# A change to a kernel

A Trainium2 kernel in raw Bass. Each change is traced through the code before it is run; then its result is given, and at the end why.

## The inputs

From the reference program:

~~~python
kernel_name = 'mk_recurrent_d2_jaxref_r8_dc5f8d'
~~~

The reference program's inputs, by name, type and shape:

~~~text
L0_attn_x: float32 [2, 1024, 128]
L0_attn_WQ: float32 [128, 128]
L0_attn_WK: float32 [128, 128]
L0_attn_WV: float32 [128, 128]
L0_attn_WO: float32 [128, 128]
L0_ffn_gate: float32 [128, 8]
L0_ffn_experts_w1: float32 [8, 128, 512]
L0_ffn_experts_w2: float32 [8, 512, 128]
L0_ffn_experts_w3: float32 [8, 128, 512]
L1_attn_W_omega: float32 [128, 128]
L1_attn_b_omega: float32 [128]
L1_attn_log_scale: float32 [128]
L1_attn_ln_gamma: float32 [512]
L1_attn_ln_beta: float32 [512]
L1_attn_W1: float32 [256, 512]
L1_attn_b1: float32 [256]
L1_attn_W2: float32 [128, 256]
L1_attn_b2: float32 [128]
L1_ffn_router_w: float32 [128, 8]
L1_ffn_w0_kernel: float32 [8, 128, 688]
L1_ffn_w1_kernel: float32 [8, 128, 688]
L1_ffn_wo_kernel: float32 [8, 688, 128]
~~~

## The kernel

This version passes the check below. Parts that the changes do not touch are left out, as marked.

~~~python
from contextlib import ExitStack
import numpy as np
import concourse.bass as bass
from concourse import mybir
ALU = mybir.AluOpType
ACT = mybir.ActivationFunctionType
F32 = mybir.dt.float32
BF16 = mybir.dt.bfloat16
I32 = mybir.dt.int32
I16 = mybir.dt.int16
AX_X = mybir.AxisListType.X
P = 128
B, S, D = 2, 1024, 128
T = B * S
NT = T // P
H, DK = 16, 8
HG = 4
NG = B * (H // HG)
QT = S // P
E = 8
# ... lines 21 to 26 left out
G1, C1 = 8, 64
SLOTS1 = E * G1 * C1
# ... lines 29 to 35 left out
BIG = 3.0e38
EPS = 1e-5
W_META, ID_META = D, D + 1
SCALE = float(DK) ** -0.5
# ... lines 40 to 48 left out
HALF_PI = float(np.float32(np.pi / 2))
# ... lines 50 to 73 left out
CHOICE_STEPS = 13
POSITION_STEPS = 22
SPREAD_BANK = (1, 3, 0, 2)
SCATTER_AT, SCATTER_EVERY = 3 * EXP_UNITS + 20, 3
# ... lines 78 to 84 stand in the diff
    steps, due = [], []
    def count(step):
        steps.append(step)
        for d in due:
# ... lines 89 to 101 left out
def routing_step(k, pair):
    turn, rest = divmod(EXP_UNITS * (k - 1) + pair, 2)
# ... lines 104 to 110 left out
def all_plans():
# ... lines 112 to 126 left out
    for k in range(NG + 1):
        plan = []
        pair = 0
        for r in range(NS):
            exps = exp_steps(r) if k < NG else []
            for i, step in enumerate(exps):
# ... lines 133 to 135 left out
                plan += routing_step(k, pair)
# ... lines 137 to 139 left out
                if k == 0 and pair % 4 == 3 and pair < 16:
                    plan.append(("logits", pair // 4))
                pair += 1
# ... lines 143 to 164 left out
def build(nc, x, WQ, WK, WV, WO, gate, w1, w2, w3, WomT, b_om, log_scale, gamma, beta, W1T, b1, W2T, b2,
# ... lines 166 to 174 left out
    with ExitStack() as ctx:
# ... lines 176 to 183 left out
        ones_d = sb("ones_d", [P, P])
# ... lines 185 to 194 left out
        rt = sb("rt", [P, 11, NT, E])
# ... lines 196 to 202 left out
        AW, MW = 101 * 256, 66 * 256
        arena = sb("arena", [P, AW + MW])
        def region(at, words, dt=F32):
            a = arena[:, at:at + words]
            return a if dt is F32 else a.bitcast(dt)
# ... lines 208 to 213 left out
        spread_w = region(23808, HG * KR, BF16).rearrange("p (w j r) -> p w j r", w=2, j=HG)
        V = region(20480, NT * H * 9).rearrange("p (n h d) -> p n h d", n=NT, h=H)
        OT = region(22784, 1024)
        mrow = region(23808, 1024, BF16).rearrange("p (s t) -> p s t", s=2)
# ... lines 218 to 225 stand in the diff
        wo_sb = region(AW + 16384, P)
        A2 = AW
        w1_sb = region(A2, 4096)
        w3_sb = region(A2 + 4096, 4096)
# ... lines 230 to 237 left out
        assert o + 1024 <= AW + MW
# ... lines 239 to 244 left out
        pscale = region(A2 + 2048, 1024)
# ... lines 246 to 248 left out
        W1g = region(12416, 1024).rearrange("p (c o) -> p c o", c=4)
# ... lines 250 to 256 left out
        XT1 = region(A2 + 12288, E * 512).rearrange("p (e g c) -> p e g c", e=E, g=G1)
        oh = region(18112, 8 * 512).rearrange("p (n c) -> p n c", n=8)
        iota = region(25280, 512)
        dest = region(25792, E * 4, I32)
        assert 25792 + E * 4 <= AW
        sums = shared[:, 0:1024].rearrange("p (a t) -> p a t", a=2)
        vecs = sb("vecs", [P, 16])
# ... lines 264 to 269 left out
        banks = ctx.enter_context(nc.psum_tensor("banks", [P, 8, 512], F32))
        psE = banks[:, 0:4, :].rearrange("p (s a) c -> p s (a c)", s=2)
        psM = banks[:, 4:6, :]
        psO = banks[:, 6:8, :].rearrange("p a c -> p (a c)")
# ... lines 274 to 277 left out
        names = """sum_ps sum_sb ld_const bc_done rows_in half_ready sqrt0_in sqrt0_out ld_spread stacked_done sel_ps sel_a sel_d ld_proj ld_moe0 ld_posr ld_L1 pads_in pads1_in xn_ready xT_ps xT_sb proj_ps
            p1_done rem_done v_ps v_sb ld_gate lg_ps lg_sb selb_ready pre_ps pre_sb routed
            m_ready m_free e_ready e_free pv_done o_evac turned mp_ready mrow_ready
            aT_ps aT_sb s_ps s_done rows_ready scattered blkpos_ready a_ps a_sb g_ps u_ps
            sg_done hid_done w1_now w3_now y_ps y_done f_done gated ew_free om_ps om_done
# ... lines 283 to 289 stand in the diff
        qk_store = [sem(f"qk_store{i}") for i in range(B)]
        slot_in = [sem(f"slot_in{i}") for i in range(3)]
        xb_in = [sem(f"xb_in{i}") for i in range(XB0)]
# ... lines 293 to 301 left out
            def link(ins):
                count[0] += 1
                ins.then_inc(Z[name], 1)
                eng.wait_ge(Z[name], count[0])
            return link
        def over_tiles(a):
            return a.unsqueeze(1).to_broadcast([P, NT, E])
        def over_experts(a):
            return a.unsqueeze(2).to_broadcast([P, NT, E])
        @block.sync
        def _(sp):
# ... lines 313 to 327 left out
            sp.wait_ge(Z["gate_zero"], 1)
# ... lines 329 to 367 left out
            def load_results():
# ... lines 369 to 372 left out
                    tiles = slice(8 * c, 8 * c + 8)
                    sp.dma_start(ya[:, tiles, :], ys[0][c * S:(c + 1) * S, :].rearrange("(n p) d -> p n d", p=P)).then_inc(ld_y[c], 16)
                    sp.dma_start(yb[:, tiles, :], ys[0][T + c * S:T + (c + 1) * S, :].rearrange("(n p) d -> p n d", p=P)).then_inc(ld_y[c], 16)
# ... lines 376 to 381 stand in the diff
                    sp.wait_ge(Z["rows_in"], 16 * 9)
                for half in range(2):
                    sp.wait_ge(Z["mrow_ready"], 2 * g + half + 1)
# ... lines 385 to 401 left out
                    sp.dma_start(dest1[0:SLOTS1, :].rearrange("(p j) o -> p (j o)", p=P), ids[:, 2 * NT:4 * NT]).then_inc(Z["pads1_in"], 16)
                elif g == 5:
                    sp.dma_start(ys[1][0:2 * T, :], pad_rows[0:2 * T, 0:D]).then_inc(Z["pads1_in"], 16)
# ... lines 405 to 415 stand in the diff
            sp.dma_start(iota, bass.AP(pos_rows.tensor, 2 * S, [[0, P], [1, 512]])).then_inc(Z["ld_L1"], 16)
            sp.dma_start(W2T_sb, W2T.rearrange("(c p) o -> p c o", p=P)).then_inc(Z["ld_L1"], 16)
            sp.dma_start(b2_sb, bass.AP(b2.tensor, 0, [[0, P], [1, D]])).then_inc(Z["ld_L1"], 16)
            def load_expert(e):
                s = e % 2
                if e >= 2:
                    sp.wait_ge(Z["g1_ps"], HT * (e - 1))
# ... lines 423 to 431 left out
            for e in range(E):
                load_expert(e)
                if e == 3:
                    sp.wait_ge(Z["scattered"], 16 * 4 * NT)
                    sp.dma_start(dest, dest1[0:SLOTS1, :].rearrange("(p j) o -> p (j o)", p=P)).then_inc(Z["dest_in"], 16)
# ... lines 437 to 447 left out
        def _(pool):
            pool.memset(V, 1.0).then_inc(Z["v_ones"], 1)
            pool.memset(mpart[:, :, :], -BIG).then_inc(Z["mem_set"], 1)
# ... lines 451 to 457 left out
            def scatter_destinations():
                for a in range(2):
                    pool.wait_ge(Z["routed"], 2 + a)
                    for n in range(NT):
                        if NT * a + n >= 4:
                            pool.wait_ge(Z["hid1_done"], (2 * (NT * a + n) - 4) // 3)
# ... lines 464 to 483 left out
            pool.wait_ge(Z["disp_ps"], G1)
            for s in range(2):
                ins = pool.memset(hT1[0:P - TW, s, 5, :], 0.0)
            ins.then_inc(Z["tail_zero"], 1)
            scatter_destinations()
            pool.wait_ge(Z["dest_in"], 16)
            for e in range(E):
                pool.wait_ge(Z["y1_done"], e + 1)
# ... lines 492 to 496 left out
        def _(act):
# ... lines 498 to 509 left out
            def across_copy(c):
                act.wait_ge(Z["xT_ps"], c + 1)
                act.copy(xnT[:, 512 * c:512 * c + 512], psM[:, 0, :]).then_inc(Z["xT_sb"], 1)
            across_copy(0)
            for c in range(4):
# ... lines 515 to 526 left out
                act.copy(V[:, 4 * c:4 * c + 4, :, 0:DK],
                         psM[:, 1, :].rearrange("p (n h d) -> p n h d", n=4, h=H)).then_inc(Z["v_sb"], 1)
# ... lines 529 to 533 left out
            act.activation(rs[:, 3, 0:2], rstd[:, 1, 0:2], ACT.Exp)
# ... lines 535 to 576 left out
            for k in range(NG + 1):
                for step in PLANS[k]:
                    if step[0] == "exp":
# ... lines 580 to 585 left out
                        act.activation(Pr[:, r % 4, heads[0]:heads[-1] + 1, 0:n],
                                       ring_e[e % 3][:, 0:len(heads) * n].rearrange("p (j c) -> p j c", j=len(heads)), ACT.Exp,
                                       scale=SCALE).then_inc(Z["e_free"], 1)
                        e += 1
                    elif step[0] == "counts":
                        act.wait_ge(Z["gates_d"], 1)
                        act.activation(rs[:, 3, :], rs[:, 2, :], ACT.Exp).then_inc(Z["gates_exp"], 1)
# ... lines 593 to 595 left out
                        if g >= 1:
                            act.wait_ge(Z["turned"], 2 * (g - 1) + half + 1)
                        act.copy(OT[:, 512 * half:512 * half + 512], O).then_inc(Z["o_evac"], 1)
                    elif step[0] == "experts0":
# ... lines 600 to 615 stand in the diff
                act.copy(xnT[:, 512 * c:512 * c + 512], psM[:, c % 2, :]).then_inc(Z["xT_sb"], 1)
            act.wait_ge(Z["gates_d"], 2)
            act.activation(rt[:, 1, :, :], rt[:, 1, :, :], ACT.Exp).then_inc(Z["gates_exp"], 1)
            for g in range(G1):
                act.wait_ge(Z["disp_ps"], g + 1)
                act.copy(XT1[:, :, g, :], psM[:, g % 2, :].rearrange("p (e c) -> p e c", e=E)).then_inc(Z["disp_sb"], 1)
            def gelu1(e, k):
                act.wait_ge(Z["g1_ps"], HT * e + k + 1)
                if not isinstance(e, int) or HT * e + k >= 2:
                    act.wait_ge(Z["hid1_done"], HT * e + k - 1)
                act.activation(act1[HP[k], k % 2, :], psE[0:HS[k][1], k % 2, 0:512],
                               ACT.Gelu_apprx_tanh).then_inc(Z["act1_done"], 1)
            for e in range(E):
                for k in range(HT):
                    gelu1(e, k)
                    if (e, k) == (2, 1):
                        act.wait_ge(Z["phi_ready"], 1)
                        act.activation(sinT, tmpB, ACT.Sin).then_inc(Z["sin_done"], 1)
                        act.activation(tmpA, tmpB, ACT.Abs).then_inc(Z["abs_ready"], 1)
                    elif (e, k) == (3, 1):
                        act.wait_ge(Z["abs_ready"], 1)
                        act.activation(cosT, tmpA, ACT.Sin, bias=vecs[:, 13:14], scale=-1.0).then_inc(Z["trig_done"], 1)
# ... lines 638 to 645 left out
                    elif (e, k) == (7, 1):
                        act.wait_ge(Z["sum_ps"], 1)
                        act.copy(sums[:, 0, :], psO[:, 0:512]).then_inc(Z["sum_sb"], 1)
            act.wait_ge(Z["sum_ps"], 2)
            act.copy(sums[:, 1, :], psO[:, 512:1024]).then_inc(Z["sum_sb"], 1)
            sqrt_of(3)
            for c in range(4):
                act.wait_ge(Z["rb_ps"], c + 1)
                act.copy(cosT[:, 512 * c:512 * c + 512], psO[:, 512 * (c % 2):512 * (c % 2) + 512]).then_inc(Z["rb_sb"], 1)
            for u in range(8):
                c, o = divmod(u, 2)
                act.wait_ge(Z["h1_pre"], u + 1)
                act.activation(h1g[:, o, 512 * c:512 * c + 512], h1g[:, o, 512 * c:512 * c + 512], ACT.Gelu,
                               bias=vecs[:, 14 + o:15 + o]).then_inc(Z["h1_act"], 1)
# ... lines 660 to 663 left out
        def _(dve):
            link = chain(dve, "dve_chain")
            def norm_moments(b):
# ... lines 667 to 673 left out
                dve.tensor_scalar(rstd[:, 0, tiles], mv[:, tiles, 1], EPS, None, ALU.add).then_inc(Z["sqrt_in"], 1)
            def norm_rows(b):
# ... lines 676 to 682 left out
                ins.then_inc(Z["xn1_ready"], 1)
            def root(var, times):
                dve.tensor_scalar(rstd[:, 0, :], var, EPS, None, ALU.add).then_inc(Z["sqrt_in"], 1)
                dve.wait_ge(Z["sqrt_out"], times)
                refine(slice(0, NT))
            def refine(tiles):
# ... lines 689 to 692 left out
                link(dve.tensor_scalar(t, t, -0.5, 1.5, ALU.mult, ALU.add))
# ... lines 694 to 703 left out
            R = [rt[:, i, :, :] for i in range(11)]
            r_ = [rs[:, i, :] for i in range(8)]
            tileS = [C[:, C_DUMP:C_DUMP + NT], C[:, C_DUMP + NT:C_DUMP + 2 * NT]]
            dve.memset(gate_sb[:, :, :], 0.0).then_inc(Z["gate_zero"], 1)
# ... lines 708 to 710 left out
            def moments(b):
# ... lines 712 to 719 left out
                dve.tensor_scalar(rstd[:, 0, tiles], mv[:, tiles, 1], EPS, None, ALU.add).then_inc(Z["sqrt0_in"], 1)
# ... lines 721 to 788 left out
            def choice0():
# ... lines 790 to 793 left out
                yield dve.tensor_tensor(sel_b[:, 0, :, :], R[2], R[3], ALU.add).then_inc(Z["selb_ready"], 1)
                yield dve.tensor_tensor(r_[2], r_[1], r_[0], ALU.subtract).then_inc(Z["gates_d"], 1)
            def positions0():
# ... lines 797 to 830 left out
                yield from picked_steps(r_[6], R[2], R[8])
                yield from picked_steps(r_[7], R[3], R[8])
                dve.tensor_copy(posn[:, 0, :], r_[6])
                yield dve.tensor_copy(posn[:, 1, :], r_[7]).then_inc(Z["routed"], 1)
                c40 = cmp[:, :].rearrange("p (j e) -> p j e", e=E)
                yield begin(dve.tensor_tensor(c40, C[:, C_BLK:C_BLK + NB0].unsqueeze(2).to_broadcast([P, NB0, E]),
                                              blk_f[:, 1, 0:E].unsqueeze(1).to_broadcast([P, NB0, E]), ALU.is_ge))
                after()
                yield begin(dve.tensor_reduce(blk_f[:, 3, :], c40, AX_X, ALU.add))
# ... lines 840 to 884 left out
            def combine(sem_, value, c):
                tiles = slice(8 * c, 8 * c + 8)
                dve.wait_ge(sem_, value)
                dve.tensor_tensor(ya[:, tiles, :], ya[:, tiles, :], yb[:, tiles, :], ALU.add).then_inc(Z["f_done"], 1)
            def finish(layer, c):
# ... lines 890 to 892 left out
                return dve.tensor_tensor(x1[:, tiles, :], x1[:, tiles, :], ya[:, tiles, :], ALU.add)
            choice, positions = choice0(), positions0()
            unit = 0
            dve.wait_ge(Z["mem_set"], 2)
            def unit_ready():
                dve.wait_ge(Z["m_ready"], unit + 1)
                return ring_m[unit % 4]
            for k in range(-1, NG + 1):
                for step in PLANS[k]:
                    if step[0] == "p1":
                        _, g, heads, i, half = step
                        n = min(512, (i + 1) * P - 512 * half)
                        ps = unit_ready()
                        part = mpart[:, :, :].rearrange("p (j i) h -> p j i h", j=HG)[:, heads[0]:heads[-1] + 1, i, half]
# ... lines 907 to 913 stand in the diff
                        ins.then_inc(Z["m_free"], 1)
                        unit += 1
                    elif step[0] == "logits":
                        c = step[1]
                        ps = unit_ready()
                        dve.tensor_copy(rt[:, 0, 4 * c:4 * c + 4, :], ps[:, 0:4 * E].rearrange("p (n e) -> p n e", e=E)).then_inc(Z["lg_sb"], 1)
                        dve.wait_ge(Z["lg_sb"], c + 1)
                        dve.sem_inc(Z["m_free"], 1)
                        unit += 1
# ... lines 923 to 926 left out
                    elif step[0] == "counts":
                        ps = unit_ready()
                        dve.tensor_copy(R[5], ps[:, 0:128].rearrange("p (n e) -> p n e", e=E))
                        dve.tensor_copy(R[6], ps[:, 256:384].rearrange("p (n e) -> p n e", e=E)).then_inc(Z["pre_sb"], 1)
                        dve.wait_ge(Z["pre_sb"], 1)
                        dve.sem_inc(Z["m_free"], 1)
                        unit += 1
                    elif step[0] == "negmax":
# ... lines 935 to 938 left out
                        dve.wait_ge(Z["m_free"], unit)
# ... lines 940 to 944 left out
                    elif step[0] == "maxrow":
                        _, g, half = step
                        ps = unit_ready()
                        if g >= 2:
                            dve.wait_ge(mrow_in[half], 64 * (g - 1))
                        dve.tensor_copy(mrow[:, g % 2, 512 * half:512 * half + 512], ps).then_inc(Z["mrow_ready"], 1)
                        dve.wait_ge(Z["mrow_ready"], 2 * g + half + 1)
                        dve.sem_inc(Z["m_free"], 1)
                        unit += 1
                    elif step[0] == "turn":
                        _, g, half = step
                        b, hq = divmod(g, H // HG)
                        ps = unit_ready().rearrange("p (n j c) -> p n j c", n=4, j=HG)
                        dve.wait_ge(Z["m_free"], unit)
                        link(dve.reciprocal(rc[:, :, :], ps[:, :, :, DK]))
                        n0 = QT * b + 4 * half
                        dve.tensor_tensor(attn[:, n0:n0 + 4, 32 * hq:32 * hq + 32].rearrange("p n (j d) -> p n j d", j=HG),
                                          ps[:, :, :, 0:DK], rc[:, :, :].unsqueeze(3).to_broadcast([P, 4, HG, DK]),
                                          ALU.mult).then_inc(Z["m_free"], 1)
                        unit += 1
# ... lines 965 to 968 left out
                    elif step[0] == "attn_turn":
                        c = step[1]
                        dve.tensor_copy(attnT0[:, 512 * c:512 * c + 512], unit_ready()).then_inc(Z["aT0_sb"], 1)
                        dve.wait_ge(Z["aT0_sb"], c + 1)
                        dve.sem_inc(Z["m_free"], 1)
                        unit += 1
                    elif step[0] == "attn_out":
                        c = step[1]
                        dve.tensor_copy(s_sb[:, 4 * c:4 * c + 4, :], unit_ready().rearrange("p (n d) -> p n d", d=D)).then_inc(Z["m_free"], 1)
                        unit += 1
                    elif step[0] == "finish":
                        if step[1] == 0:
                            dve.wait_ge(Z["m_free"], unit)
                            dve.wait_ge(Z["ld_posr"], 16)
                        link(finish(0, step[1]))
                    elif step[0] == "norm":
                        (norm_moments, norm_rows)[step[1]](0)
                    elif step[0] == "x_turn":
                        c = step[1]
                        dve.tensor_copy(xnT[:, 512 * c:512 * c + 512], unit_ready()).then_inc(Z["xT0_sb"], 1)
                        dve.wait_ge(Z["xT0_sb"], c + 1)
                        dve.sem_inc(Z["m_free"], 1)
                        unit += 1
                    elif step[0] == "logits1":
                        dve.tensor_copy(R[0][:, 0:QT, :], unit_ready()[:, 0:QT * E].rearrange("p (n e) -> p n e", e=E)).then_inc(Z["m_free"], 1)
                        unit += 1
            assert next(choice, None) is None and next(positions, None) is None
            dve.wait_ge(Z["s_done"], 2)
            for c in range(2, 4):
# ... lines 998 to 1011 stand in the diff
            link(dve.tensor_reduce(r_[0], R[0], AX_X, ALU.max))
            dve.tensor_tensor(R[1], R[0], over_experts(r_[0]), ALU.subtract).then_inc(Z["gates_d"], 1)
            dve.wait_ge(Z["gates_exp"], 2)
            link(dve.tensor_reduce(r_[0], R[1], AX_X, ALU.add))
            link(dve.reciprocal(r_[1], r_[0]))
            link(dve.tensor_tensor(R[0], R[1], over_experts(r_[1]), ALU.mult))
            first_max(R[0], r_[0], R[2], R[4], r_[4])
            link(dve.tensor_tensor(R[4], R[2], R[0], ALU.mult))
            link(dve.tensor_tensor(R[1], R[0], R[4], ALU.subtract))
            first_max(R[1], r_[1], R[3], R[4], r_[4])
            dve.tensor_copy(sel_b[:, 0, :, :], R[2])
            dve.tensor_copy(sel_b[:, 1, :, :], R[3]).then_inc(Z["selb_ready"], 1)
# ... lines 1024 to 1059 stand in the diff
                                         pscale[:, 512 * (c % 2):512 * (c % 2) + 512], ALU.add,
                                         ALU.mult).then_inc(Z["om_done"], 1)
            for a in range(2):
                link(dve.tensor_tensor(r_[4], r_[6 + a], r_[2 + a], ALU.subtract))
                link(dve.tensor_scalar(r_[5], r_[6 + a], 0.0, None, ALU.is_gt))
                link(dve.scalar_tensor_tensor(r_[2 + a], r_[2 + a], 32.0, C[:, C_GRP:C_GRP + NT], ALU.mult, ALU.add))
                link(dve.scalar_tensor_tensor(r_[2 + a], r_[4], 1.0 / 16.0, r_[2 + a], ALU.mult, ALU.add))
                link(dve.tensor_tensor(r_[2 + a], r_[2 + a], tileS[a], ALU.subtract))
                link(dve.tensor_tensor(r_[2 + a], r_[2 + a], r_[5], ALU.mult))
                link(dve.tensor_tensor(r_[2 + a], r_[2 + a], tileS[a], ALU.add))
                dve.tensor_copy(posn[:, a, :], r_[2 + a]).then_inc(Z["routed"], 1)
            def summed_half(c, t, b):
                cols = slice(S * b, S * b + S)
                link(dve.tensor_tensor_scan(t[:, cols], ones_f[:, 0:1].to_broadcast([P, S]), ctxT[:, c, cols], 0.0, ALU.mult, ALU.add))
            def averaged(t):
                tv = t.rearrange("p (b t) -> p b t", b=B)
                link(dve.tensor_tensor(tv, tv, rpos.unsqueeze(1).to_broadcast([P, B, S]), ALU.mult))
            def phase_half(b):
                cols = slice(S * b, S * b + S)
                dve.wait_ge(Z["om_done"], 4)
                link(dve.tensor_tensor_scan(tmpB[:, cols], ones_f[:, 0:1].to_broadcast([P, S]), tmpA[:, cols], 0.0, ALU.mult, ALU.add))
            def phase_less(w):
                link(dve.scalar_tensor_tensor(tmpB, tmpA, -w, tmpB, ALU.mult, ALU.add))
            def first_layer_centred():
                dve.wait_ge(Z["wg_ps"], 1)
                for c in range(4):
                    ins = dve.tensor_tensor(W1g[:, c, :], W1g[:, c, :], psO[:, 512:768], ALU.subtract)
                ins.then_inc(Z["wg_done"], 1)
            def recurrence(e, k):
# ... lines 1089 to 1092 left out
                elif (e, k) == (0, 5):
                    link(dve.tensor_scalar(tmpA, tmpB, 1.0 / TWO_PI, ROUND, ALU.mult, ALU.add))
# ... lines 1095 to 1103 left out
                elif (e, k) == (2, 3):
                    dve.wait_ge(Z["sin_done"], 1)
# ... lines 1106 to 1127 left out
                elif (e, k) == (5, 3):
                    dve.tensor_tensor(ctxT[:, 2, :], ctxT[:, 2, :], tmpB, ALU.add).then_inc(Z["ctx_ready"], 1)
                elif (e, k) == (5, 5):
                    dve.tensor_tensor(ctxT[:, 3, :], ctxT[:, 3, :], tmpA, ALU.subtract).then_inc(Z["ctx_ready"], 1)
                elif (e, k) == (6, 1):
                    link(dve.tensor_tensor(s_sb, xn, b2_sb.unsqueeze(1).to_broadcast([P, NT, D]), ALU.add))
# ... lines 1134 to 1145 left out
            def hidden1(s, e, k):
                dve.wait_ge(Z["act1_done"], HT * e + k + 1)
                if k < HT - 1:
                    dve.wait_ge(Z["u1_ps"], (HT - 1) * e + k + 1)
# ... lines 1150 to 1152 left out
                dve.tensor_tensor(hT1[HP[k], s, k, :], psE[HP[k], k % 2, at:at + 512], act1[HP[k], k % 2, :],
                                  ALU.mult).then_inc(Z["hid1_done"], 1)
            def result1(e):
# ... lines 1156 to 1158 left out
                dve.tensor_copy(yb1[:, e % 4, :, :], psM[:, e % 2, :].rearrange("p (m d) -> p m d", m=4)).then_inc(Z["y1_done"], 1)
# ... lines 1160 to 1173 left out
            def attended(c):
                dve.wait_ge(Z["h2_ps"], c + 1)
                tiles = slice(4 * c, 4 * c + 4)
                dve.tensor_tensor(s_sb[:, tiles, :], psM[:, c % 2, :].rearrange("p (n d) -> p n d", d=D),
                                  s_sb[:, tiles, :], ALU.add).then_inc(Z["s1_done"], 1)
# ... lines 1179 to 1200 left out
        def _(pe):
# ... lines 1202 to 1228 left out
            def counts(l, n, ps):
# ... lines 1230 to 1232 left out
                pe.matmul(ps[:, 256:256 + n], ones_b, chosen, start=True, stop=True).then_inc(Z["pre_ps"], 1)
# ... lines 1234 to 1299 left out
            unit = 0
            e = 0
            loaded = -1
            def unit_free():
                if unit >= 4:
                    pe.wait_ge(Z["m_free"], unit - 3)
                return ring_m[unit % 4]
            pe.wait_ge(Z["rows_in"], 16 * 9)
            for k in range(-1, NG + 1):
                for step in PLANS[k]:
# ... lines 1310 to 1325 left out
                    elif step[0] == "p1":
# ... lines 1327 to 1333 left out
                        ps = unit_free()
# ... lines 1335 to 1341 left out
                    elif step[0] == "logits":
                        pe.wait_ge(Z["ld_gate"], 32)
                        ps = unit_free()
# ... lines 1345 to 1349 left out
                    elif step[0] == "counts":
                        ps = unit_free()
# ... lines 1352 to 1355 left out
                    elif step[0] == "maxrow":
                        _, g, half = step
                        pe.wait_ge(Z["mp_ready"], 2 * g + half + 1)
                        ps = unit_free()
                        for i in range(4):
                            for j in range(HG):
                                ins = pe.matmul(ps[32 * j:32 * j + 32, P * i:P * i + P],
                                                MP[:, g % 2, j * QT + 4 * half + i, :], ident_b, start=True, stop=True)
                        ins.then_inc(Z["m_ready"], 1)
                        unit += 1
# ... lines 1366 to 1379 left out
                    elif step[0] == "turn":
                        _, g, half = step
                        pe.wait_ge(Z["o_evac"], 2 * g + half + 1)
                        ps = unit_free()
                        for n in range(4):
                            q = P * (4 * half + n)
                            ins = pe.transpose(ps[:, P * n:P * n + P], OT[:, q:q + P], ident)
# ... lines 1387 to 1389 left out
                        unit += 1
                    elif step[0] == "experts0":
                        pe.wait_ge(Z["e_free"], e)
                        pe.wait_ge(Z["m_free"], unit)
                        experts0()
                        pe.wait_ge(Z["y_done"], NB0)
                    elif step[0] == "attn_turn":
                        ps = unit_free()
                        for n in range(4):
                            ins = pe.transpose(ps[:, P * n:P * n + P], attn[:, 4 * step[1] + n, :], ident)
                        ins.then_inc(Z["m_ready"], 1)
                        unit += 1
                    elif step[0] == "attn_out":
                        c = step[1]
                        ps = unit_free()
                        pe.wait_ge(Z["aT0_sb"], c + 1)
                        for n in range(4):
                            q = P * (4 * c + n)
                            ins = pe.matmul(ps[:, P * n:P * n + P], attnT0[:, q:q + P], wo_sb, start=True, stop=True)
                        ins.then_inc(Z["m_ready"], 1)
                        unit += 1
                    elif step[0] == "x_turn":
                        ps = unit_free()
                        pe.wait_ge(Z["xn1_ready"], 1)
                        for n in range(4):
                            ins = across(4 * step[1] + n, ps[:, P * n:P * n + P])
                        ins.then_inc(Z["m_ready"], 1)
                        unit += 1
                    elif step[0] == "logits1":
                        ps = unit_free()
                        pe.wait_ge(Z["xT0_sb"], 2)
                        for n in range(QT):
                            ins = pe.matmul(ps[:, E * n:E * n + E], xnT[:, P * n:P * n + P], gate_sb[:, 1, 0:E], start=True, stop=True)
                        ins.then_inc(Z["m_ready"], 1)
                        unit += 1
            pe.wait_ge(Z["m_free"], unit)
            for c in range(2, 4):
                for n in range(4):
                    ins = pe.transpose(psM[:, c % 2, P * n:P * n + P], attn[:, 4 * c + n, :], ident)
                ins.then_inc(Z["aT_ps"], 1)
            for c in range(2, 4):
                pe.wait_ge(Z["aT_sb"], 2)
                for n in range(4):
# ... lines 1433 to 1443 stand in the diff
                for n in range(4):
                    ins = across(4 * c + n, psM[:, c % 2, P * n:P * n + P])
                ins.then_inc(Z["xT_ps"], 1)
            pe.wait_ge(Z["xT_sb"], 6)
            for n in range(QT, NT):
# ... lines 1449 to 1462 stand in the diff
                if g >= 2:
                    pe.wait_ge(Z["disp_sb"], g - 1)
# ... lines 1465 to 1470 stand in the diff
                if k == 0:
                    pe.wait_ge(w_in[s], 48 * uses)
                if e == 0 and k == 0:
                    pe.wait_ge(Z["disp_sb"], G1)
                if not isinstance(e, int) or HT * e + k >= 2:
                    pe.wait_ge(Z["act1_done"], HT * e + k - 1)
                if k == 1 and e:
                    pe.wait_ge(Z["hid1_done"], HT * e)
                if k == HT - 1:
                    pe.matmul(psE[:, k % 2, 0:512], up_tail[s], XT1[:, e, :, :], start=True, stop=True).then_inc(Z["g1_ps"], 1)
                    return
                pe.matmul(psE[0:hn, k % 2, 0:512], ew[s][0][:, h0:h0 + hn], XT1[:, e, :, :], start=True, stop=True).then_inc(Z["g1_ps"], 1)
                if not isinstance(e, int) or HT * e + k >= 2:
                    pe.wait_ge(Z["hid1_done"], HT * e + k - 1)
                pe.matmul(psE[0:hn, k % 2, 512:1024], ew[s][1][:, TW + h0:TW + h0 + hn], XT1[:, e, :, :], start=True, stop=True).then_inc(Z["u1_ps"], 1)
            def down1(s, e):
                pe.wait_ge(wo_in[s], 48 * (e // 2 + 1))
                pe.wait_ge(Z["hid1_done"], HT * (e + 1))
                if e >= 2:
                    pe.wait_ge(Z["y1_done"], e - 1)
                if e == 0:
                    pe.wait_ge(Z["tail_zero"], 1)
                for m in range(4):
                    for k in range(HT):
                        ins = pe.matmul(psM[:, e % 2, P * m:P * m + P], hT1[HD[k], s, k, P * m:P * m + P], ew[s][2][HD[k], k, :],
                                        start=(k == 0), stop=(k == HT - 1))
                ins.then_inc(Z["ew_free"], 1)
            def moments(a, src):
                pe.wait_ge(*((Z["ctx_ready"], 2) if a == 0 else (Z["sq_done"], 4)))
                for f in range(4):
                    for c in range(4):
                        ins = pe.matmul(psO[32 * c:32 * c + 32, 512 * a:512 * a + 512], ones_d[:, 0:32], src[f][:, 512 * c:512 * c + 512],
# ... lines 1503 to 1514 left out
            for a in range(2):
                pe.wait_ge(Z["sum_sb"], a + 1)
                for n in range(4):
                    ins = pe.transpose(psO[:, 512 * a + P * n:512 * a + P * n + P], sums[:, a, P * n:P * n + P], ident)
            ins.then_inc(Z["st_ps"], 1)
            def spread_scales():
                pe.wait_ge(Z["rb_diag"], 1)
                for c in range(4):
                    if c >= 2:
                        pe.wait_ge(Z["rb_sb"], c - 1)
                    pe.matmul(psO[:, 512 * (c % 2):512 * (c % 2) + 512], ones_f[:, :], sinT[:, 512 * c:512 * c + 512],
                              start=True, stop=True).then_inc(Z["rb_ps"], 1)
            def layer_1(u):
# ... lines 1528 to 1530 left out
                for f in range(4):
                    ins = pe.matmul(psE[:, u % 2, 0:512], W1g[:, f, P * o:P * o + P], ctxT[:, f, 512 * c:512 * c + 512],
                                    start=(f == 0), stop=(f == 3))
                ins.then_inc(Z["h1_ps"], 1)
            def layer_2(c):
# ... lines 1536 to 1538 left out
                for n in range(4):
                    q = P * (4 * c + n)
                    for o in range(2):
                        ins = pe.matmul(psM[:, c % 2, P * n:P * n + P], h1g[:, o, q:q + P], W2T_sb[:, o, :], start=(o == 0), stop=(o == 1))
                ins.then_inc(Z["h2_ps"], 1)
            for c in range(4):
                layer_1(2 * c)
                layer_1(2 * c + 1)
                if c == 0:
                    spread_scales()
                    pe.wait_ge(Z["y1_done"], E)
# ... lines 1550 to 1610 left out
~~~

## The check

Each version is built for the chip and then run in the instruction-level simulator with its race detector on. The run must end, and the outputs must be finite and agree with the reference within bounds. A version can fail by a data race, a semaphore race, a deadlock, NaN or inf, wrong values, a read of memory that it has not written, or a refusal by the build. The simulator fills memory that was never written with NaN and refuses most reads of bytes that still belong to an earlier tile.

## Change 1, to the kernel above

~~~diff
--- before.py
+++ after.py
@@ -78,7 +78,7 @@
 EXPERTS_AT = (6, 3)
 MIDDLE = {2: [("attn_turn", 0)], 4: [("attn_turn", 1)], 7: [("attn_out", 0)], 9: [("attn_out", 1)],
           16: [("combine", 0)], 19: [("combine", 1)], 21: [("gate", 0), ("gate", 1)], 25: [("finish", 0)], 26: [("finish", 1)],
-          28: [("norm", 0)], 32: [("norm", 1)], 36: [("x_turn", 0)], 38: [("x_turn", 1)], 41: [("logits1",)]}
+          28: [("norm", 0)], 33: [("root",)], 35: [("norm", 1)], 39: [("x_turn", 0)], 41: [("x_turn", 1)], 45: [("logits1",), ("scale",)]}
 MAX_TILES = ((3, 0, 2, 1), (7, 4, 6, 5))
 OPENING, LEAD, ROW_DELAY = 22, 40, 3
 def maxima_stream():
@@ -218,8 +218,7 @@
         MP = region(24832, 1024, BF16).rearrange("p (s m c) -> p s m c", s=2, m=32)
         x_in = region(AW + 12288, 2048).rearrange("p (n d) -> p n d", d=D)
         wqkv = region(AW + 14336, 512).rearrange("p (w d) -> p w d", w=4)
-        masked = region(AW + 14848, 1024, BF16).rearrange("p (s c) -> p s c", s=4)
-        tail_mask = region(AW + 15872, 512)
+        tail_mask = region(AW + 16512, 256, BF16)
         mpart = sb("mpart", [P, 32, 2])
         msm = sb("msm", [P, 4, 32])
         rc = sb("rc", [P, 4, HG])
@@ -283,7 +282,7 @@
             phi_ready abs_ready trig_done ctx_ready sq_done st_ps wprep cb_ps rb_diag rb_ps
             rb_sb h1_ps h1_pre h1_act h2_ps s1_done out_done dve_chain route_op gates_exp gates_d v_ones
             r_done p2_done mem_set zero_o x2_done wg_ps wg_done el_done sqrt_in sqrt_out
-            y1_done disp_ps disp_sb oh_ready dest_in sin_done u1_ps g1_ps hid1_done act1_done gate_zero tail_zero xn1_ready aT0_sb xT0_sb"""
+            y1_done disp_ps disp_sb oh_ready dest_in sin_done u1_ps g1_ps hid1_done act1_done gate_zero tail_zero xn1_ready aT0_sb xT0_sb ld_vecs"""
         Z = {n: sem(n) for n in names.split()}
         mrow_in = [sem(f"mrow_in{i}") for i in range(2)]
         ld_x = [sem(f"ld_x{i}") for i in range(2)]
@@ -376,6 +375,11 @@
                 sp.dma_start(x1, x_t).then_inc(Z["ld_posr"], 16)
             for g in range(NG):
                 if g == EXPERTS_AT[0] + 1:
+                    sp.dma_start(vecs[:, 0:1], b_om.rearrange("(p o) -> p o", o=1)).then_inc(Z["ld_vecs"], 16)
+                    sp.dma_start(vecs[:, 1:2], log_scale.rearrange("(p o) -> p o", o=1)).then_inc(Z["ld_vecs"], 16)
+                    sp.dma_start(vecs[:, 2:6], gamma.rearrange("(c p) -> p c", p=P), allow_slow_non_contiguous=True).then_inc(Z["ld_vecs"], 16)
+                    sp.dma_start(vecs[:, 6:10], beta.rearrange("(c p) -> p c", p=P), allow_slow_non_contiguous=True).then_inc(Z["ld_vecs"], 16)
+                    sp.dma_start(vecs[:, 10:12], b1.rearrange("(c p) -> p c", p=P), allow_slow_non_contiguous=True).then_inc(Z["ld_vecs"], 16)
                     first_blocks()
                     later_blocks()
                 if g == 0:
@@ -405,11 +409,6 @@
             sp.wait_ge(Z["pv_done"], NG * NS)
             sp.dma_start(WomT_sb, WomT).then_inc(Z["ld_L1"], 16)
             sp.dma_start(W1g, W1T.rearrange("(c p) o -> p c o", p=P)).then_inc(Z["ld_L1"], 16)
-            sp.dma_start(vecs[:, 0:1], b_om.rearrange("(p o) -> p o", o=1)).then_inc(Z["ld_L1"], 16)
-            sp.dma_start(vecs[:, 1:2], log_scale.rearrange("(p o) -> p o", o=1)).then_inc(Z["ld_L1"], 16)
-            sp.dma_start(vecs[:, 2:6], gamma.rearrange("(c p) -> p c", p=P), allow_slow_non_contiguous=True).then_inc(Z["ld_L1"], 16)
-            sp.dma_start(vecs[:, 6:10], beta.rearrange("(c p) -> p c", p=P), allow_slow_non_contiguous=True).then_inc(Z["ld_L1"], 16)
-            sp.dma_start(vecs[:, 10:12], b1.rearrange("(c p) -> p c", p=P), allow_slow_non_contiguous=True).then_inc(Z["ld_L1"], 16)
             sp.wait_ge(Z["f_done"], 2)
             sp.dma_start(pscale, bass.AP(pos_rows.tensor, 0, [[0, P], [1, S]])).then_inc(Z["ld_L1"], 16)
             sp.dma_start(rpos, bass.AP(pos_rows.tensor, S, [[0, P], [1, S]])).then_inc(Z["ld_L1"], 16)
@@ -600,16 +599,17 @@
                         experts0()
                     elif step[0] == "gate":
                         gate_half(0, step[1])
-                    elif step == ("norm", 0):
+                    elif step[0] == "root":
                         sqrt_of(1)
+                    elif step[0] == "scale":
+                        act.wait_ge(Z["ld_vecs"], 16 * 5)
+                        act.activation(vecs[:, 12:13], vecs[:, 1:2], ACT.Exp).then_inc(Z["el_done"], 1)
             for c in range(2, 4):
                 act.wait_ge(Z["aT_ps"], c - 1)
                 act.copy(attnT[:, 512 * c:512 * c + 512], psM[:, c % 2, :]).then_inc(Z["aT_sb"], 1)
             for c in range(2, 4):
                 act.wait_ge(Z["s_ps"], c - 1)
                 act.copy(s_sb[:, 4 * c:4 * c + 4, :], psM[:, c % 2, :].rearrange("p (n d) -> p n d", d=D)).then_inc(Z["s_done"], 1)
-            act.wait_ge(Z["ld_L1"], 16 * 12)
-            act.activation(vecs[:, 12:13], vecs[:, 1:2], ACT.Exp).then_inc(Z["el_done"], 1)
             sqrt_of(2)
             for c in range(2, 4):
                 act.wait_ge(Z["xT_ps"], 3 + c)
@@ -907,7 +907,7 @@
                         if len(heads) > 1:
                             ins = dve.tensor_reduce(part, ps[:, 0:len(heads) * n].rearrange("p (j c) -> p j c", j=len(heads)), AX_X, ALU.max)
                         elif i // 4 == half:
-                            ins = dve.tensor_tensor_reduce(masked[:, unit % 4, 0:n], ps[:, 0:n], tail_mask[:, 512 - n:512], 1.0, -BIG,
+                            ins = dve.tensor_tensor_reduce(ps[:, 0:n], ps[:, 0:n], tail_mask[:, 512 - n:512], 1.0, -BIG,
                                                            ALU.add, ALU.max, part)
                         else:
                             ins = dve.tensor_reduce(part, ps[:, 0:n], AX_X, ALU.max)
@@ -998,14 +998,6 @@
                 link(finish(0, c))
             norm_moments(1)
             norm_rows(1)
-            dve.wait_ge(Z["el_done"], 1)
-            dve.memset(vecs[:, 13:14], HALF_PI)
-            link(dve.tensor_scalar(pscale, pscale, vecs[:, 12:13], None, ALU.mult))
-            dve.wait_ge(Z["cb_ps"], 1)
-            link(dve.tensor_tensor(vecs[:, 14:16], psO[:, 0:2], vecs[:, 10:12], ALU.add))
-            for c in range(4):
-                ins = dve.tensor_scalar(W1g[:, c, :], W1g[:, c, :], vecs[:, 2 + c:3 + c], None, ALU.mult)
-            ins.then_inc(Z["wprep"], 1)
             dve.wait_ge(Z["lg_ps"], 1)
             dve.tensor_copy(R[0][:, QT:NT, :], psE[:, 0, 0:QT * E].rearrange("p (n e) -> p n e", e=E)).then_inc(Z["lg_sb"], 1)
             dve.wait_ge(Z["lg_sb"], 5)
@@ -1024,36 +1016,42 @@
             dve.wait_ge(Z["pre_ps"], 2)
             pre = [R[5], R[6]]
             tot = [R[7], R[8]]
-            for a in range(2):
-                dve.tensor_copy(pre[a], psM[:, 1, 128 * a:128 * a + 128].rearrange("p (n e) -> p n e", e=E))
-                ins = dve.tensor_copy(tot[a], psM[:, 1, 256 + 128 * a:384 + 128 * a].rearrange("p (n e) -> p n e", e=E))
-            ins.then_inc(Z["pre_sb"], 1)
+            dve.tensor_copy(rt[:, 5:9, :, :], psM[:, 1, :].rearrange("p (a n e) -> p a n e", a=4, e=E)).then_inc(Z["pre_sb"], 1)
             dve.wait_ge(Z["pre_sb"], 2)
             def pair(a):
                 return a.rearrange("p (g i) e -> p g i e", i=2)
             for a in range(2):
-                link(dve.tensor_tensor(pair(pre[a])[:, :, 1, :], pair(pre[a])[:, :, 1, :], pair(tot[a])[:, :, 0, :], ALU.add))
+                ins = dve.tensor_tensor(pair(pre[a])[:, :, 1, :], pair(pre[a])[:, :, 1, :], pair(tot[a])[:, :, 0, :], ALU.add)
             link(dve.tensor_tensor(pair(R[9])[:, :, 0, :], pair(tot[0])[:, :, 0, :], pair(tot[0])[:, :, 1, :], ALU.add))
             link(dve.tensor_scalar(pair(R[9])[:, :, 0, :], pair(R[9])[:, :, 0, :], float(C1), None, ALU.min))
+            link(dve.tensor_tensor(pair(pre[1]), pair(pre[1]),
+                                   pair(R[9])[:, :, 0, :].unsqueeze(2).to_broadcast([P, G1, 2, E]), ALU.add))
+            dve.scalar_tensor_tensor(R[4], pre[0], 1.0, R[2], ALU.add, ALU.mult)
+            link(dve.scalar_tensor_tensor(R[10], pre[1], 1.0, R[3], ALU.add, ALU.mult))
+            link(dve.tensor_tensor(R[4], R[4], R[10], ALU.add))
+            for n in range(0, NT, 2):
+                if n >= 8:
+                    dve.wait_ge(Z["disp_ps"], n // 2 - 3)
+                dve.tensor_tensor(oh[:, n % 8:n % 8 + 2, :].rearrange("p i (e c) -> p i e c", e=E),
+                                  iota[:, 0:C1].unsqueeze(1).unsqueeze(1).to_broadcast([P, 2, E, C1]),
+                                  R[4][:, n:n + 2, :].unsqueeze(3).to_broadcast([P, 2, E, C1]), ALU.is_equal).then_inc(Z["oh_ready"], 1)
+            dve.wait_ge(Z["el_done"], 1)
+            dve.memset(vecs[:, 13:14], HALF_PI)
+            link(dve.tensor_scalar(pscale, pscale, vecs[:, 12:13], None, ALU.mult))
+            dve.wait_ge(Z["cb_ps"], 1)
+            link(dve.tensor_tensor(vecs[:, 14:16], psO[:, 0:2], vecs[:, 10:12], ALU.add))
+            for c in range(4):
+                ins = dve.tensor_scalar(W1g[:, c, :], W1g[:, c, :], vecs[:, 2 + c:3 + c], None, ALU.mult)
+            ins.then_inc(Z["wprep"], 1)
+            dve.wait_ge(Z["oh_ready"], G1)
             slots = C[:, C_SLOT:C_SLOT + NT * E].rearrange("p (n e) -> p n e", e=E)
             for a in range(2):
-                if a == 1:
-                    for i in range(2):
-                        link(dve.tensor_tensor(pair(pre[1])[:, :, i, :], pair(pre[1])[:, :, i, :], pair(R[9])[:, :, 0, :], ALU.add))
                 picked(r_[2 + a], R[2 + a], pre[a], R[4])
                 link(dve.tensor_tensor(R[10], pre[a], slots, ALU.add))
                 picked(r_[6 + a], R[2 + a], R[10], R[4])
                 link(dve.tensor_scalar(r_[5], r_[2 + a], float(C1), None, ALU.is_lt))
                 link(dve.tensor_tensor(r_[6 + a], r_[6 + a], r_[5], ALU.mult))
                 link(dve.tensor_tensor(rows[a][:, :, W_META], r_[a], r_[5], ALU.mult))
-            for n in range(0, NT, 2):
-                if n >= 8:
-                    dve.wait_ge(Z["disp_ps"], n // 2 - 3)
-                dve.tensor_scalar(oh[:, n % 8, :], iota, r_[6][:, n:n + 1], None, ALU.is_equal)
-                link(dve.tensor_scalar(oh[:, (n + 1) % 8, :], iota, r_[6][:, n + 1:n + 2], None, ALU.is_equal))
-                dve.scalar_tensor_tensor(oh[:, n % 8, :], iota, r_[7][:, n:n + 1], oh[:, n % 8, :], ALU.is_equal, ALU.add)
-                dve.scalar_tensor_tensor(oh[:, (n + 1) % 8, :], iota, r_[7][:, n + 1:n + 2], oh[:, (n + 1) % 8, :],
-                                         ALU.is_equal, ALU.add).then_inc(Z["oh_ready"], 1)
             for c in range(4):
                 dve.wait_ge(Z["om_ps"], c + 1)
                 dve.scalar_tensor_tensor(tmpA[:, 512 * c:512 * c + 512], psE[:, c // 2, 512 * (c % 2):512 * (c % 2) + 512], vecs[:, 0:1],
@@ -1433,11 +1431,6 @@
                     q = P * (4 * c + n)
                     ins = pe.matmul(psM[:, c % 2, P * n:P * n + P], attnT[:, q:q + P], wo_sb, start=True, stop=True)
                 ins.then_inc(Z["s_ps"], 1)
-            pe.wait_ge(Z["ld_L1"], 16 * 12)
-            for o in range(2):
-                for c in range(4):
-                    ins = pe.matmul(psO[:, o:o + 1], W1g[:, c, P * o:P * o + P], vecs[:, 6 + c:7 + c], start=(c == 0), stop=(c == 3))
-            ins.then_inc(Z["cb_ps"], 1)
             pe.wait_ge(Z["s_done"], 2)
             pe.wait_ge(Z["xn1_ready"], 2)
             for c in range(2, 4):
@@ -1449,14 +1442,15 @@
                 ins = pe.matmul(psE[:, 0, E * (n - QT):E * (n - QT) + E], xnT[:, P * n:P * n + P], gate_sb[:, 1, 0:E], start=True, stop=True)
             ins.then_inc(Z["lg_ps"], 1)
             counts(1, 256, psM[:, 1, :])
-            pe.wait_ge(Z["ld_L1"], 16 * 12)
+            pe.wait_ge(Z["ld_L1"], 16 * 7)
             for c in range(4):
                 pe.matmul(psE[:, c // 2, 512 * (c % 2):512 * (c % 2) + 512], WomT_sb, xnT[:, 512 * c:512 * c + 512],
                           start=True, stop=True).then_inc(Z["om_ps"], 1)
-            pe.wait_ge(Z["wprep"], 1)
-            for c in range(4):
-                ins = pe.matmul(psO[:, 512:768], ones_d[:, :], W1g[:, c, :], start=(c == 0), stop=(c == 3))
-            ins.then_inc(Z["wg_ps"], 1)
+            pe.wait_ge(Z["ld_L1"], 16 * 7)
+            for o in range(2):
+                for c in range(4):
+                    ins = pe.matmul(psO[:, o:o + 1], W1g[:, c, P * o:P * o + P], vecs[:, 6 + c:7 + c], start=(c == 0), stop=(c == 3))
+            ins.then_inc(Z["cb_ps"], 1)
             pe.wait_ge(Z["pre_sb"], 2)
             for g in range(G1):
                 pe.wait_ge(Z["oh_ready"], g + 1)
@@ -1465,6 +1459,10 @@
                 for i in range(2):
                     ins = pe.matmul(psM[:, g % 2, :], xn[:, 2 * g + i, :], oh[:, (2 * g + i) % 8, :], start=(i == 0), stop=(i == 1))
                 ins.then_inc(Z["disp_ps"], 1)
+            pe.wait_ge(Z["wprep"], 1)
+            for c in range(4):
+                ins = pe.matmul(psO[:, 512:768], ones_d[:, :], W1g[:, c, :], start=(c == 0), stop=(c == 3))
+            ins.then_inc(Z["wg_ps"], 1)
             pe.wait_ge(Z["om_done"], 4)
             def up1(s, e, k, uses):
                 h0, hn = HS[k]
~~~

### Trace

**Step 1. The hunks in order.**
- `MIDDLE`: `root` splits out of `norm`, later steps slide, and `scale` is added at 45.
- Regions: `masked` goes, and `tail_mask` becomes 512 bf16 at AW+16512.
- Names: semaphore `ld_vecs`.
- SP: five `vecs` loads move to g = EXPERTS_AT[0]+1 = 7 and count on `ld_vecs`. They leave `ld_L1`.
- ACT: `sqrt_of(1)` moves to `root`, the Exp into `vecs[:, 12:13]` moves to `scale`, and the `ld_L1` wait goes.
- DVE p1: the masked reduce writes back into its PSUM bank.
- DVE tail: the `el_done`/`pscale`/`wprep` block moves behind a new one-hot build from `R[4]`. One copy fills `rt[:, 5:9]`.
- PE: the `cb_ps` block moves behind om, `wg_ps` behind dispatch, and the waits become 16*7.

**Step 2. Plan steps.** Is any wait order cyclic? DVE raises `sqrt_in` at 28, ACT answers at 33, and DVE's `norm_rows` at 35 takes the root. ACT's work before 33 needs only DVE and PE steps of earlier positions in this order. DVE's printed branches have no `root` or `scale`, so an elif chain passes over them. Whether position 45 exists in the plan is decided in lines that are left out.

**Step 3. tail_mask.** `wo_sb` occupies AW+16384 to AW+16512. The mask takes 256 words, ending at AW+16768, below MW = 16896. Its writer and the region list at 230 to 237 are left out, so neither overlap nor its fill can be settled here. A value of magnitude 3e38 fits bf16's range.

**Step 4. In-place reduce.** Is `ps[:, 0:n]` legal as output? It is fp32, and the Trainium skill's PSUM page allows VectorE 4-byte writes and one PSUM tensor input. The second input is in SBUF. The bank is freed by `ins.then_inc(Z["m_free"], 1)`, which that same instruction carries, so PE's `unit_free` still covers the new write.

**Step 5. vecs.** PE's `cb_ps` matmuls read `vecs[:, 6:10]` while waiting only on `ld_L1`. Who orders them? ACT waits `ld_vecs` 80 in `scale`, and its later copies raise `s_done`. PE has `pe.wait_ge(Z["s_done"], 2)` before these matmuls, so the loads are ordered through ACT. DVE reads of columns 0, 2 to 5 and 10 to 11 follow its `el_done` wait. These loads are safe.

**Step 6. ld_L1 count.** What remains is WomT, W1g, pscale, rpos, iota, W2T and b2, which makes 7. The constant 16*7 agrees.

**Step 7. Who tells DVE that those seven loads landed?** Before, ACT waited `16 * 12` and then raised `el_done`. DVE waited `el_done` ahead of everything that reads pscale, W1g or iota. Now ACT's `el_done` says only that the five `vecs` loads arrived, so each DVE reader needs another edge.

Its first reader of an `ld_L1` load is the one-hot loop:
`iota[:, 0:C1].unsqueeze(1)...` at n = 0, 2, 4, 6, with no wait in the loop for n < 8.

The printed waits ahead of it in DVE's tail are `s_done` 2, the norm waits, `lg_ps` 1, `lg_sb` 5, `gates_exp` 2, `pre_ps` 2, `pre_sb` 2 and the chain. Each one's source:
- `s_done` and `gates_exp` come from ACT, which no longer waits `ld_L1` in any printed line.
- `lg_ps` comes from PE before its first `ld_L1` wait, since the earlier one went out with the `cb_ps` block.
- `pre_ps` 2 comes from `counts(1, 256, psM[:, 1, :])`, which PE issues just before `pe.wait_ge(Z["ld_L1"], 16 * 7)`.
- `pre_sb` and `lg_sb` are DVE's own.

None of these carries the iota DMA.

**Step 8. Could an earlier wait cover it?** SP issues iota after `pv_done` NG*NS and after `f_done` 2. `f_done` is raised by DVE itself in `combine`. That orders the DMA's issue after some work and gives no completion. A wait for iota in `finish` could not serve `finish(0, 0)`, which runs inside the plans before all of `pv_done`. The bodies of `finish`, `norm_moments`, `norm_rows`, `first_max` and `counts` are partly left out. Apart from `first_max`, they are shared between halves or layers, which leaves little room for such a wait. The DMA page of the Trainium skill says that only the full semaphore increment means the data has landed, so having been issued long before closes nothing.

**Step 9. Later trips.** At n = 8 DVE waits `disp_ps` 1. PE raises it after its `ld_L1` 112 wait, so n = 8 to 14 are ordered. By the same edge `pscale` and `W1g`, read after the loop, are ordered, and `cb_ps` gives `W1g` a second one. Only the first four one-hot builds, n = 0, 2, 4 and 6, stand open. PE cannot close them, because its dispatch waits for `oh_ready` from them.

**Step 10. Values.** The copy gives rt 5, 6, 7, 8 = pre0, pre1, tot0, tot1, matching columns 0, 128, 256, 384. `R[4]` holds position+1 where chosen and 0 elsewhere. The 1-based iota implied by the `is_gt 0.0` test on `r_[6 + a]` matches it, and positions from 64 up hit nothing in 64 columns. Operands are partition plus three dims, within the 3-D tensor_tensor layout. `R[4]` is reused by `picked` only after `oh_ready` G1.

**Step 11. Tail order.** For g ≥ 2 PE waits `disp_sb` g-1, which ACT provides. `wg_ps` writes bank 7 after `wprep`, while `cb_ps` sits in bank 6. DVE's `oh_ready`, `disp_ps`, `cb_ps` and `wprep` waits have no cycle: PE's cb matmuls need no one-hot.

**Step 12. Weighing.** The certain gap on the printed lines is the DVE read of `iota` against its DMA write, with nothing ordering them on any schedule. The detector should report it even if the load lands early in time. If it landed late, the read could also meet stale or unwritten words, a weaker second possibility. The unseen mask region and plan length come after it. The forecast is a data race on iota, unless a hidden helper holds an `ld_L1` wait.

Verdict before the run: it fails with a data race (chance of passing: 17 in 100).

### Result

The version failed with a data race.

~~~text
RaceCondition: Single-core race (core 0)
READ(arena) without proper synchronization with prior op WRITE(arena) that updates ld_L1 to 80, but this READ only waited on ld_L1 >= 0. The prior op is SDMA packets on HWDGE queue of SP (qSPDynamicHW) engines 0,1,2,3,4,5,6,7,8,9,10,11,12,13,14,15 (#182 on engine 0).
Prior Instruction I-358 :  SP DMACopy out=[dt.float32@arena_set+25280:[[42752, 128], [1, 512]]] in=[dt.float32@in_pos_rows_dram_set+2048:[[0, 128], [1, 512]]] queue=qSPDynamicHW mode=Copy oob_is_err=True cce_op=AluOpType.bypass single_packet=False ant_dge_precooked=True  update:S[ld_L1]+=16
Current Instruction I-3992 : DVE TensorTensor wait:S[dve_chain]>=138 out=[dt.float32@arena_set+18112:[[42752, 128], [1, 1024]]] in=[dt.float32@arena_set+25280:[[42752, 128], [0, 2], [0, 8], [1, 64]], dt.float32@rt_set+512:[[1408, 128], [1, 16], [0, 64]]] op=AluOpType.is_equal  update:S[oh_ready]++1
~~~

## Trying a fix

Step 7 found this fault: I-3992 is the first `iota` one-hot build, I-358 its load, bringing `ld_L1` to 80. DVE must wait for all seven loads, 112: a wait for 80 could be filled by engine completions of the later loads.

~~~diff
--- before.py
+++ after.py
@@ -1030,4 +1030,5 @@
             link(dve.scalar_tensor_tensor(R[10], pre[1], 1.0, R[3], ALU.add, ALU.mult))
             link(dve.tensor_tensor(R[4], R[4], R[10], ALU.add))
+            dve.wait_ge(Z["ld_L1"], 16 * 7)
             for n in range(0, NT, 2):
                 if n >= 8:
~~~

The wait precedes all four open builds, n = 0 to 6, and also covers `pscale`, `W1g` and `rpos` directly. Seven increments of 16 reach 112, and their issue needs only `pv_done` and `f_done` 2, both raised before the tail, so no cycle arises. What remains is a fault hidden behind this one: the new place of `tail_mask`, or values of the rebuilt one-hot. Both look sound on the printed lines. Chance of passing: 85 in 100.

The patched version passed the check.

The patched version passes, and the reported race is gone; it was not run on a chip. The wait cures the fault at the cost of DVE waiting there for all seven loads. "Both look sound on the printed lines" says too much for `tail_mask`: its writer and part of the region list are left out, so its new place could not be settled there. "their issue needs only `pv_done` and `f_done` 2" omits SP's earlier waits, such as `mrow_ready`. No hunk was tested alone.

## Why change 1 failed

A read needs an order after the full completion of the DMA that fills its bytes; that the full increment is what counts comes from the DMA page of the Trainium skill. Before the change `el_done`, raised by ACT after its `ld_L1` wait, gave DVE that order. PE's first `ld_L1` wait, which went out with the `cb_ps` block, gave it a second time through `lg_ps` and `pre_ps`; the change took away both. On a chip nothing would hold the read back either, so a late load would give wrong one-hots; that was not run.

The trace in hindsight. The forecast was right. Step 7 decided it: it listed the waits ahead of n = 0 and found none carrying `ld_L1`. Step 9 rightly confined the gap to n = 0, 2, 4 and 6. Its "PE cannot close them" holds for the dispatch only: an `ld_L1` wait on PE ahead of `counts` could, through `pre_ps`. Steps 2, 3 and 8 rested partly on left-out lines, and step 10 inferred the base of `iota`. The patched version passes with those parts unchanged, so the check finds no fault in the plan's position 45, the mask's place, the in-place PSUM reduce, the `vecs` loads or the one-hot values, though none was tested alone. The stale words of step 12, which the message does not report, would be a consequence of the same gap.

To carry over. When a wait on a load's semaphore is dropped from an engine or moved later on it, list every other engine that had that load ordered through a signal the first engine raised after it, and check each one's first read, including reads moved ahead of that signal.
